# A change to a kernel

A Trainium2 kernel in raw Bass. Each change is traced through the code before it is run; then its result is given, and at the end why.

## The inputs

From the reference program:

~~~python
kernel_name = 'mk_seq_postln_d2_jaxref_r4_42e2cf'
~~~

The reference program's inputs, by name, type and shape:

~~~text
L0_attn_x: float32 [2, 1024, 512]
L0_attn_wq: float32 [512, 512]
L0_attn_wk: float32 [512, 128]
L0_attn_wv: float32 [512, 128]
L0_attn_wo: float32 [512, 512]
L0_ffn_w_fc: float32 [2048, 512]
L0_ffn_w_proj: float32 [512, 2048]
L1_attn_Wqk: float32 [512, 512]
L1_attn_bqk: float32 [512]
L1_attn_Wv: float32 [512, 512]
L1_attn_bv: float32 [512]
L1_attn_Wu: float32 [512, 512]
L1_attn_bu: float32 [512]
L1_attn_Wo: float32 [512, 512]
L1_attn_bo: float32 [512]
L1_attn_ln_g: float32 [512]
L1_attn_ln_b: float32 [512]
L1_ffn_gate_w: float32 [16, 512]
L1_ffn_w_gate_up: float32 [16, 512, 704]
L1_ffn_w_down: float32 [16, 352, 512]
L1_ffn_shared_gate_up: float32 [512, 1408]
L1_ffn_shared_down: float32 [704, 512]
~~~

## The kernel

This version passes the check below. Parts that the changes do not touch are left out, as marked.

~~~python
from contextlib import ExitStack
import numpy as np
import concourse.bass as bass
from concourse import mybir
P = 128
D = 512
KC = D // P
B, N = 2, 1024
NT = B * N // P
TB = N // P
HQ, HKV, HD = 32, 8, 16
GQ = HQ // HKV
KV = HKV * HD
FF = 4 * D
# ... lines 15 to 20 left out
STEPS = -(-(B * N * TOPK // GS + NE - 1) // LANES)
NG = LANES * STEPS
# ... lines 23 to 27 left out
F32, F16, BF16 = mybir.dt.float32, mybir.dt.float16, mybir.dt.bfloat16
# ... lines 29 to 31 left out
AX = mybir.AxisListType
def run_tiles(eng, n, stages):
    lag = max(l for l, _ in stages)
    def step(s, par):
        for l, fn in stages:
# ... lines 37 to 51 left out
    return sum(len(range(r, STEPS, STREAMS)) for r in range(s % STREAMS)) + s // STREAMS
def unrolled(n, stages):
    for s in range(n + max(lag for lag, _ in stages)):
        for lag, fn in stages:
            if 0 <= s - lag < n:
                fn(s - lag)
def after(eng, sem, count):
    if not isinstance(count, int) or count > 0:
        eng.wait_ge(sem, count)
class Phase:
    def __init__(self, nc, name):
        self.nc, self.name = nc, name
        self.ctx, self.sem_ctx, self.held = ExitStack(), ExitStack(), []
# ... lines 65 to 71 left out
            def _(pool):
                for s in self.held:
                    pool.sem_clear(s)
        self.sem_ctx.__exit__(*e)
        return self.ctx.__exit__(*e)
    def sb(self, name, shape, dt):
        return self.ctx.enter_context(self.nc.sbuf_tensor(f"{self.name}_{name}", shape, dt))
    def ps(self, name, shape, dt):
        return self.ctx.enter_context(self.nc.psum_tensor(f"{self.name}_{name}", shape, dt))
    def sem(self, name):
        self.held.append(self.sem_ctx.enter_context(self.nc.semaphore(f"{self.name}_{name}")))
        return self.held[-1]
    def sems(self, names):
        return [self.sem(n) for n in names.split()]
    def block(self):
        return self.nc.Block()
def products(pe, out, lhs_hi, lhs_lo, rhs_hi, rhs_lo, chunks):
    last = None
    for k in range(chunks):
        for n, (a, b) in enumerate(((lhs_hi, rhs_hi), (lhs_hi, rhs_lo), (lhs_lo, rhs_hi))):
            last = pe.matmul(out, a(k), b(k), start=(k == 0 and n == 0), stop=(k == chunks - 1 and n == 2))
    return last
def transpose_parts(pe, out, parts, m):
    for part in range(2):
        for k in range(out.shape[2]):
# ... lines 97 to 185 stand in the diff
                dve.scalar_tensor_tensor(m.wqkv_l[:, :, :], w_qkv[:, :, :], WS, m.wqkv_h[:, :, :],
                                         ALU.mult, ALU.subtract).then_inc(lo_done, 1)
# ... lines 188 to 212 stand in the diff
        t1 = [f.sb(f"t1{u}", [P, HQ + HKV, HD], F32) for u in range(2)]
        t2 = [f.sb(f"t2{u}", [P, HQ + HKV, HD], F32) for u in range(2)]
        rot = t1
        stack = [f.sb(f"stack{u}", [P, HB, 64], F16) for u in range(2)]
        pad = f.sb("pad", [P, 1], F32)
        ps_xt = [f.ps(f"ps_xt{u}", [P, 2, KC, P], F16) for u in range(2)]
        ps_qkv = f.ps("ps_qkv", [P, 1024], F32)
        ps_v = f.ps("ps_v", [P, 512], F32)
        ps_q = [f.ps(f"ps_q{u}", [P, 8, P], F16) for u in range(2)]
        ps_k = f.ps("ps_k", [P, 8, P], F16)
        xh_done, xl_done, xt_done, xt_evac, proj_done, v_done = f.sems(
            "xh_done xl_done xt_done xt_evac proj_done v_done")
# ... lines 225 to 231 stand in the diff
                    pe.wait_ge(xl_done, t + 1)
                    after(pe, xt_evac, t - 1)
                    transpose_parts(pe, ps_xt[u], x2[u], m).then_inc(xt_done, 1)
                def proj(t, u):
                    pe.wait_ge(xt_evac, t + 1)
                    after(pe, rope_done, t)
                    after(pe, v_done, t)
                    for at, size, out in ((0, D, ps_qkv[:, 0:D]), (D, KV, ps_qkv[:, D:D + KV]), (D + KV, KV, ps_v[:, 0:KV])):
                        last = products(pe, out, lambda k: xT[u][:, 0, k, :],
                                        lambda k: xT[u][:, 1, k, :], lambda k: m.wqkv_h[:, k, at:at + size],
                                        lambda k: m.wqkv_l[:, k, at:at + size], KC)
                    last.then_inc(proj_done, 1)
                def tr(t, u):
# ... lines 245 to 248 left out
                    after(pe, kevac, t)
                    for g, out in enumerate((ps_q[0], ps_q[1], ps_k)):
                        for r in range(8):
# ... lines 252 to 258 stand in the diff
                    after(act, xt_done, t - 1)
                    act.activation(x2[u][:, 0, :], m.X[:, t + b * TB, :], ACT.Copy).then_inc(xh_done, 1)
                def vals(t, u):
                    act.wait_ge(proj_done, t + 1)
                    act.activation(V[:, t, :, 0:HD], ps_v[:, 0:KV].rearrange(
                        "p (h d) -> p h d", d=HD), ACT.Copy, scale=1.0 / WS).then_inc(v_done, 1)
                def qhi(t, u):
                    act.wait_ge(rot_done, t + 1)
                    after(act, tr_done, t - 1)
                    for at in (0, 2 * HD):
                        last = act.activation(stack[u][:, 0:HQ, at:at + HD], rot[u][:, 0:HQ, :], ACT.Copy)
                    last.then_inc(qhi_done, 1)
                def evac(t, u):
                    act.wait_ge(tr_done, t + 1)
                    for g in range(2):
# ... lines 274 to 280 stand in the diff
                    dve.memset(stack[u][:, :, 3 * HD:64], 0.0).then_inc(halves, 1)
                dve.wait_ge(halves, 2)
                for u in range(2):
                    dve.memset(stack[u][:, HQ:HB, 3 * HD:3 * HD + 1], -1.0).then_inc(init_done, 1)
                dve.memset(V[:, :, :, HD + 1:32], 0.0)
                dve.memset(V[:, :, :, HD:HD + 1], 1.0).then_inc(init_done, 1)
                def xevac(t, u):
# ... lines 288 to 290 left out
                def rope(t, u):
# ... lines 292 to 295 left out
                    qk = ps_qkv[:, 0:D + KV].rearrange("p (h d) -> p h d", d=HD)
                    cos = m.rope[:, 0, t, :][:, None, :].to_broadcast([P, H, HD])
# ... lines 298 to 300 left out
                    sins = m.rope[:, 1, t, :].rearrange("p (i e) -> p i e", e=2)
# ... lines 302 to 305 left out
                def qlo(t, u):
                    dve.wait_ge(qhi_done, t + 1)
                    dve.tensor_tensor(stack[u][:, 0:HQ, HD:2 * HD], rot[u][:, 0:HQ, :], stack[u][:, 0:HQ, 0:HD],
                                      ALU.subtract).then_inc(qlo_done, 1)
# ... lines 310 to 316 stand in the diff
                def xlo(t, u):
                    pool.wait_ge(xh_done, t + 1)
                    after(pool, xt_done, t - 1)
                    pool.tensor_tensor(x2[u][:, 1, :], m.X[:, t + b * TB, :], x2[u][:, 0, :],
                                       ALU.subtract).then_inc(xl_done, 1)
                def rotate(t, u):
                    after(pool, tr_done, t - 1)
                    pool.wait_ge(rope_done, t + 1)
                    pool.tensor_tensor(rot[u][:, :, :], t1[u][:, :, :], t2[u][:, :, :], ALU.add).then_inc(rot_done, 1)
                def keys(t, u):
                    pool.wait_ge(rot_done, t + 1)
                    pool.tensor_tensor(pad[:, :], m.minus_half[:, :], m.minus_half[:, :], ALU.add)
                    k = rot[u][:, HQ:HQ + HKV, :]
                    blocks = stack[u][:, HQ:HB, :].rearrange("p (j c) d -> p j c d", c=2)
                    for c in range(2):
                        for at in (0, HD):
                            last = pool.tensor_copy(blocks[:, :, c, at:at + HD], k)
                    last.then_inc(khi_done, 1)
                    pool.wait_ge(khi_done, t + 1)
# ... lines 336 to 342 stand in the diff
        self.stats = [f.sb(f"{name}_stats{u}", [P, n, 6], F32) for u in range(2)]
        self.pad = f.sb(f"{name}_pad", [P, 1], F32)
        self.mv = [f.sb(f"{name}_mv{u}", [P, 2], F32) for u in range(2)]
        self.var = [f.sb(f"{name}_var{u}", [P, 1], F32) for u in range(2)]
        self.rstd = [f.sb(f"{name}_rstd{u}", [P, 1], F32) for u in range(2)]
        self.s_stats, self.s_mv, self.s_var, self.s_rstd, self.s_used = f.sems(
            f"{name}_stats {name}_mv {name}_var {name}_rstd {name}_used")
    def statistics(self, dve, x, t, u):
# ... lines 351 to 357 left out
        dve.tensor_scalar(self.var[u][:, :], self.mv[u][:, 1:2], self.eps, None, ALU.add).then_inc(self.s_var, 1)
# ... lines 359 to 363 left out
    def normalize(self, dve, out, x, t, u):
        dve.wait_ge(self.s_rstd, t + 1)
        dve.tensor_scalar(out, x, self.mv[u][:, 0:1], self.rstd[u][:, :], ALU.subtract, ALU.mult).then_inc(self.s_used, 1)
# ... lines 367 to 371 left out
        for at in range(0, HQ // 4, per):
# ... lines 373 to 377 left out
def attention_order():
# ... lines 379 to 390 left out
    last = [max(q for q, (y, _) in enumerate(QUADS) if y == x) for x in range(len(UNITS))]
    while ns < len(scores) or nt < 2 * len(QUADS) or nv < 2 * len(QUADS) or nc_ < len(UNITS) or nw < TB:
# ... lines 393 to 420 left out
        when, _, kind = min((max(w, pe), p, k) for w, p, k in ready)
# ... lines 422 to 463 left out
        if kind == "v":
# ... lines 465 to 468 left out
            if nv % 2 and nv // 2 == last[x]:
                act = max(act, v_end[nv]) + EXP
                o_end[x] = act
# ... lines 472 to 478 stand in the diff
    mask_q = m.masks16[:, 0, :][:, None, :]
    mask_k = m.masks16[:, 1, :][:, None, :]
    with Phase(nc, f"attn{b}") as f:
# ... lines 482 to 487 left out
        ps_s = f.ps("ps_s", [P, 4, 512], F32)
        ps_ot = ps_s[:, 1, :].bitcast(F16).rearrange("p (a k c) -> p a k c", a=2, k=KC)
        ps_t = f.ps("ps_t", [P, 3, 2, 256], F32)
        ps_o = f.ps("ps_o", [P, 512], F32)
        ring_done, ring_free, clear_done, top_done, mt_done = f.sems("ring_done ring_free clear_done top_done mt_done")
        mt_in = [f.sem(f"mt_in{u}") for u in range(2)]
        t_done, exp_done, v_done, o_evac, rec_done = f.sems("t_done exp_done v_done o_evac rec_done")
        o2 = [f.sb(f"o2{u}", [P, 2, D], F16) for u in range(2)]
        wT = [f.sb(f"wT{u}", [P, 2, KC, P], F16) for u in range(2)]
        r_ = [f.sb(f"r{u}", [P, D], F32) for u in range(2)]
# ... lines 498 to 503 stand in the diff
                for kind, *a in ORDER:
                    if kind == "s":
                        r, x, qt, c, at, per, n = a
                        pair = 8 * UNITS[x][1] + at
# ... lines 508 to 514 left out
                        for h in range(per):
                            for par in range(2):
                                s = slice(64 * par, 64 * par + 64)
                                last = pe.matmul(banks[par][:, h, :], QT[s, pair + h, qt * P:(qt + 1) * P],
# ... lines 519 to 541 left out
                    if kind == "v":
# ... lines 543 to 552 left out
                        last.then_inc(v_done, 1)
# ... lines 554 to 574 left out
            def _(act):
                for kind, *a in ORDER:
# ... lines 577 to 583 left out
                    if kind == "v":
# ... lines 585 to 587 left out
                        act.wait_ge(v_done, a[0] + 1)
                        after(act, ring_done, summed.get(x - 2, 0))
                        act.activation(oT[x % 2][:, :, :].rearrange("p a q -> p (a q)"), ps_o[:, :], ACT.Copy).then_inc(o_evac, 1)
                    if kind == "h":
# ... lines 592 to 594 left out
                        act.activation(o2[t % 2][:, 0, :], m.O[:, t, :], ACT.Copy).then_inc(oh_done, 1)
            @block.vector
            def _(dve):
# ... lines 598 to 600 left out
                for kind, *a in ORDER:
                    if kind == "s":
                        r, x, qt, c, at, per, n = a
                        dve.wait_ge(ring_done, r + 1)
                        dve.tensor_reduce(mx[x % 2][:, c, :, at:at + per],
                                          ps_s[:, 2 * (r % 2):2 * (r % 2) + 2, 0:per * n].rearrange("p e (h k) -> p e h k", k=n),
                                          AX.X, ALU.max).then_inc(ring_free, 1)
                        drained = r + 1
                    if kind == "m":
                        x, = a
                        dve.wait_ge(ring_free, drained)
                        rows = top[x % 2][:, 0:16].rearrange("p (e a) -> p e a", e=2)
                        if UNITS[x][0] >= 4:
                            dve.tensor_tensor(rows, mx[x % 2][:, 0], mx[x % 2][:, 1], ALU.max).then_inc(top_done, 1)
                        else:
                            dve.tensor_copy(rows, mx[x % 2][:, 0]).then_inc(top_done, 1)
# ... lines 617 to 638 left out
                    if kind == "w":
                        t, = a
                        dve.wait_ge(y_done, t + 1)
                        dve.scalar_tensor_tensor(r_[t % 2][:, :], ps_y, 1.0 / WS, m.X[:, t + b * TB, :],
                                                 ALU.mult, ALU.add).then_inc(r_done, 1)
                        dve.wait_ge(r_done, t + 1)
                        ln.statistics(dve, r_[t % 2][:, None, :], t, t % 2)
                    if kind == "n":
                        t, = a
# ... lines 648 to 653 stand in the diff
                        pool.wait_ge(oh_done, t + 1)
                        after(pool, ot_done, t - 1)
                        pool.tensor_tensor(o2[t % 2][:, 1, :], m.O[:, t, :], o2[t % 2][:, 0, :], ALU.subtract).then_inc(ol_done, 1)
                    if kind == "w":
# ... lines 658 to 669 stand in the diff
        self.g = [f.sb(f"{name}_g{u}", [P, 1], F32) for u in range(2)]
        self.limit = [f.sb(f"{name}_limit{u}", [P, 2], F32) for u in range(2)]
        self.s_max, self.s_limit, self.s_clipped = f.sems(f"{name}_max {name}_limit {name}_clipped")
    def apply(self, dve, x, t, u):
        dve.tensor_reduce(self.g[u][:, :], x, AX.X, ALU.max, apply_absolute_value=True).then_inc(self.s_max, 1)
        dve.wait_ge(self.s_max, t + 1)
        for n, sign in enumerate((1.0, -1.0)):
# ... lines 677 to 681 left out
def ternary_ffn(nc, m, d):
    NB = FF // D
    NK = FF // P
    with Phase(nc, "ffn") as f:
# ... lines 686 to 697 left out
        raw = [f.sb(f"raw{u}", [P, D], F32) for u in range(4)]
        raw_in = [f.sem(f"raw_in{u}") for u in range(4)]
        w1h_done, w1l_done = f.sems("w1h_done w1l_done")
        ln_x = LayerNorm(f, m, "lnx", 1e-6)
        sums = [f.sb(f"sums{u}", [P, NB], F32) for u in range(2)]
# ... lines 703 to 708 left out
        xh_done, xl_done, fc_done, gelu_done, back_done, shift_done, hn_done = f.sems(
            "xh_done xl_done fc_done gelu_done back_done shift_done hn_done")
        whole_done, square_done, var_done, rstd_done = f.sems("whole_done square_done var_done rstd_done")
        hh_done, hl_done, y_done, r_done = f.sems("hh_done hl_done y_done r_done")
        xt_in = [f.sem(f"xt_in{u}") for u in range(2)]
        ht_in = [[f.sem(f"ht_in{u}{part}") for part in range(2)] for u in range(2)]
        with f.block() as block:
            @block.sync
            def _(sp):
                def xt(t):
# ... lines 719 to 724 left out
                def ht(part):
                    def fn(t):
                        u = t % 2
                        sp.wait_ge(hl_done if part else hh_done, t + 1)
                        after(sp, y_done, t - 1)
                        sp.dma_start_transpose(out=hT[u][:, part, :, :], in_=h2[u][:, part, :]).then_inc(ht_in[u][part], 16)
                    return fn
                def next_layer(t):
# ... lines 733 to 735 left out
                    sp.dma_start(raw[t % 4][:, :], w[k * P:(k + 1) * P, :]).then_inc(raw_in[t % 4], 16)
                unrolled(NT, [(0, next_layer), (3, xt), (5, ht(0)), (5, ht(1))])
            @block.tensor
            def _(pe):
# ... lines 740 to 749 left out
                def proj(t):
                    u = t % 2
                    after(pe, r_done, t - 1)
                    for part in range(2):
                        pe.wait_ge(ht_in[u][part], 16 * (t // 2 + 1))
# ... lines 755 to 760 left out
            def _(act):
                def gelu(*banks):
                    def fn(t):
                        for n in banks:
                            act.wait_ge(fc_done, t * NB + n + 1)
                            act.activation(h[t % 2][:, n, :], ps_fc[n][:, :], ACT.Gelu, scale=m.gamma[:, 0:1],
                                           accum_out=sums[t % 2][:, n:n + 1]).then_inc(gelu_done, 1)
                    return fn
                def square(t):
# ... lines 770 to 772 left out
                    act.activation(hn[u][:, :], h[u][:, :, :].rearrange("p n k -> p (n k)"), ACT.Square,
                                   bias=back[u][:, :], accum_out=spread[u][:, :]).then_inc(square_done, 1)
                def xhi(t):
# ... lines 776 to 778 left out
                    act.activation(x2[u][:, 0, :], xn[u][:, :], ACT.Copy).then_inc(xh_done, 1)
                def hhi(t):
# ... lines 781 to 783 left out
                    act.activation(h2[u][:, 0, :], hn[u][:, :], ACT.Copy).then_inc(hh_done, 1)
# ... lines 785 to 795 left out
            def _(dve):
# ... lines 797 to 804 left out
                def xlo(t):
# ... lines 806 to 844 left out
            def _(pool):
                def h_root(t):
                    u = t % 2
                    after(pool, hn_done, t - 1)
                    pool.wait_ge(var_done, t + 1)
                    pool.tensor_tensor(rstd[u][:, :], var[u][:, :], m.minus_half[:, :], ALU.pow).then_inc(rstd_done, 1)
                    pool.wait_ge(back_done, t + 1)
                    pool.wait_ge(rstd_done, t + 1)
                    pool.tensor_tensor(shift[u][:, :], back[u][:, :], rstd[u][:, :], ALU.mult).then_inc(shift_done, 1)
                unrolled(NT, [(7, lambda t: ln_r.root(pool, t, t % 2)), (4, h_root), (0, lambda t: ln_x.root(pool, t, t % 2))])
# ... lines 855 to 858 left out
class ExpertSplit:
# ... lines 860 to 862 left out
        self.raw = [f.sb(f"sp_raw{u}", [P, 2 * FE], F32) for u in range(ring)]
        self.parts = [f.sb(f"sp_parts{u}", [P, 2 * 2 * FE], F16) for u in range(ring)]
        self.raw_in = [f.sem(f"sp_raw_in{u}") for u in range(ring)]
        self.stored = [f.sem(f"sp_stored{u}") for u in range(ring)]
        self.hi_done, self.lo_done = f.sems("sp_hi_done sp_lo_done")
# ... lines 868 to 872 left out
    def part(self, i, c):
        _, k, kd, rows, width = self.piece(i)
# ... lines 875 to 879 left out
    def load(self, sp, i):
        e, k, kd, rows, width = self.piece(i)
        after(sp, self.lo_done, i - self.ring + 1)
        raw = self.raw[i % self.ring][0:rows, 0:width]
        sem = self.raw_in[i % self.ring]
# ... lines 885 to 893 left out
    def store(self, sp, i):
        if i >= self.kept:
            return
        e, k, kd, _, width = self.piece(i)
        sp.wait_ge(self.lo_done, i + 1)
        table, at = (self.m.gate_d, k) if kd is None else (self.m.down_d, kd)
# ... lines 900 to 911 left out
    def high(self, act, i):
        u, turn = i % self.ring, i // self.ring
        _, _, _, rows, width = self.piece(i)
# ... lines 915 to 918 left out
    def low(self, dve, i):
        _, _, _, rows, width = self.piece(i)
# ... lines 921 to 923 left out
    def spread(self, fn, eng, tiles):
        def at(t):
# ... lines 926 to 935 left out
def linear_features(nc, m, d):
    with Phase(nc, "lin") as f:
# ... lines 938 to 951 left out
        k_done, v_done, u_done, kv_done, kt_done, kth_done, ktl_done, kvh_done, kvl_done = f.sems(
            "k_done v_done u_done kv_done kt_done kth_done ktl_done kvh_done kvl_done")
        split = ExpertSplit(f, m, d, 6, 0, LIN_EXPERTS, 0)
        with f.block() as block:
            @block.sync
            def _(sp):
                sp.wait_ge(b_zero, 1)
                for i, n in enumerate(("bqk", "bv", "bu", "bo")):
                    for row in (0, LO_ROW):
                        sp.dma_start(brow[row:row + 1, i, :], d[f"L1_attn_{n}"][None, :]).then_inc(b_in, 16)
                split.transfers(sp)
                for i, n in enumerate(("ln_g", "ln_b")):
                    sp.dma_start(m.ln_gb[:, i, :], d[f"L1_attn_{n}"][None, :].to_broadcast([P, D])).then_inc(m.gb_in, 16)
                split.wait_stored(sp)
            @block.tensor
            def _(pe):
                def xt(t):
# ... lines 969 to 1003 left out
            def _(act):
                def xhi(t):
# ... lines 1006 to 1036 left out
            def _(dve):
# ... lines 1038 to 1043 left out
                def xevac(t):
# ... lines 1045 to 1077 left out
            def _(pool):
                pool.memset(m.U[0:LO_ROW + 1, NT - 4:NT, :], 0.0).then_inc(b_zero, 1)
                pool.memset(m.ones_row[:, :], 1.0).then_inc(ones_done, 1)
                def xlo(t):
                    u = t % 2
                    pool.wait_ge(xh_done, t + 1)
                    after(pool, xt_done, t - 1)
                    pool.tensor_tensor(x2[u][:, 1, :], m.X[:, t, :], x2[u][:, 0, :], ALU.subtract).then_inc(xl_done, 1)
                def minus_one(t):
                    u = t % 2
                    pool.wait_ge(k1_done, t + 1)
                    pool.tensor_tensor(relu[u][:, :], e[u][:, :], m.ones[:, 0:1].to_broadcast([P, D]),
                                       ALU.subtract).then_inc(k_done, 1)
                unrolled(NT, [(0, xlo), (2, minus_one)])
def linear_output_and_route(nc, m, d):
    with Phase(nc, "out") as f:
# ... lines 1094 to 1115 left out
        with f.block() as block:
            @block.sync
            def _(sp):
                sp.dma_start(gate[:, :], d["L1_ffn_gate_w"]).then_inc(gate_in, 16)
                sp.dma_start(m.tables[:, :], d["consts"][:, TABLES + 32:CONST_COLS]).then_inc(tables_in, 16)
                def rows(t):
                    sp.wait_ge(xl_done, t + 1)
                    sp.dma_start(x2_rows[t], x2[t % 2][:, :, :].rearrange("p a n -> p (a n)")).then_inc(stored[t % 2], 16)
                unrolled(NT, [(0, split.spread(split.load, sp, NT)), (3, split.spread(split.store, sp, NT)), (5, rows)])
                split.wait_stored(sp)
                sp.wait_ge(tables_in, 16)
                for u in range(2):
                    sp.wait_ge(stored[u], 16 * NT // 2)
            @block.tensor
            def _(pe):
# ... lines 1131 to 1155 left out
                def xt(t):
# ... lines 1157 to 1172 left out
            def _(act):
# ... lines 1174 to 1187 left out
                def xhi(t):
# ... lines 1189 to 1193 left out
                def xevac(t):
# ... lines 1195 to 1234 left out
            def _(pool):
                def wlo(t):
                    u = t % 2
                    pool.wait_ge(wh_done, t + 1)
                    after(pool, wt_done, t - 1)
                    pool.tensor_tensor(w2[u][:, 1, :], w[u][:, :], w2[u][:, 0, :], ALU.subtract).then_inc(wl_done, 1)
                def xlo(t):
                    u = t % 2
                    pool.wait_ge(xh_done, t + 1)
                    after(pool, xt_done, t - 1)
                    after(pool, stored[u], 16 * (t // 2))
                    pool.tensor_tensor(x2[u][:, 1, :], m.X[:, t, :], x2[u][:, 0, :], ALU.subtract).then_inc(xl_done, 1)
                unrolled(NT, [(1, wlo), (0, lambda t: ln_q.root(pool, t, t % 2)),
                              (3, lambda t: ln_r.root(pool, t, t % 2)), (5, xlo)])
class SharedHalf:
# ... lines 1250 to 1269 left out
    def turn(self, pe, t):
        pe.wait_ge(self.hl_done, t + 1)
        after(pe, self.ht_evac, t)
        for part in range(2):
            for k, (at, size) in enumerate(FCH):
                last = pe.transpose(self.ps_h[0:size, part, k, :], self.h2[t % 2][:, part, at:at + size], self.m.ident16[:, :])
        last.then_inc(self.ht_done, 1)
# ... lines 1277 to 1280 left out
        for k, (_, size) in enumerate(FCH):
# ... lines 1282 to 1347 left out
            def _(sp):
                for c in range(NT // 2):
                    sp.wait_ge(ln.s_used, 2 * c + 2)
                    sp.dma_start(out_rows[:, 2 * c:2 * c + 2, :], m.X[:, 2 * c:2 * c + 2, :]).then_inc(out_done, 16)
                sp.wait_ge(out_done, 16 * NT // 2)
            @block.tensor
            def _(pe):
                unrolled(NT, [(3, lambda t: half.down(pe, t)), (2, lambda t: half.turn(pe, t)),
                              (0, lambda t: half.gate_up(pe, t))])
            @block.scalar
            def _(act):
                unrolled(NT, [(1, lambda t: half.high(act, t)), (2, lambda t: half.evacuate(act, t)),
                              (0, lambda t: half.tanh(act, t))])
# ... lines 1361 to 1377 left out
            def _(pool):
                def fetch(t):
                    if t == 0:
                        for u in range(2):
                            pool.wait_ge(m.y_out[u], 16 * ((STEPS + 1 - u) // 2))
                    for c in range(2):
                        after(pool, yg_used, 2 * t - 2)
                        pool.indirect_dma_start(yg[t % 2][:, c, :], None, m.y_d, bass.IndirectOffsetOnAxis(
                            ap=m.slot[:, c * NT + t:c * NT + t + 1], axis=0)).then_inc(yg_in[t % 2][c], 16)
                unrolled(NT, [(4, lambda t: ln.root(pool, t, t % 2)), (1, lambda t: half.low(pool, t)), (2, fetch)])
def dispatch(nc, m):
    NB = 2 * NT
    with Phase(nc, "disp") as f:
# ... lines 1391 to 1406 left out
        rows = f.sb("rows", [STEPS, P], F32)
# ... lines 1408 to 1410 left out
        total = f.sb("total", [P, NT], F32)
# ... lines 1412 to 1419 left out
        before = ps_pre[:, :].rearrange("p (b e) -> p b e", e=NE)
# ... lines 1421 to 1427 left out
        with f.block() as block:
            @block.vector
            def _(dve):
# ... lines 1431 to 1464 left out
                def bases():
                    total = incl[1]
# ... lines 1467 to 1511 left out
                for at in range(0, NG, 2 * NT):
                    size = min(2 * NT, NG - at)
# ... lines 1514 to 1519 left out
            def _(pe):
                def counts(t):
                    if t == 4:
                        pe.wait_ge(step, 2)
                        pe.wait_ge(hot_done, 1)
                        flat = hot16[:, :, :].rearrange("p b e -> p (b e)")
                        pe.matmul(ps_pre[:, :], earlier[:, :], flat, start=True, stop=True)
                        pe.matmul(ps_tot[:, :], ones16[:, :], flat, start=True, stop=True).then_inc(count_done, 1)
                def tokens(t):
                    if t == NT - 1:
                        pe.wait_ge(rows_in, 16)
                        pe.transpose(ps_pre[:, 0:STEPS], rows[:, :], m.ident[0:STEPS, 0:STEPS]).then_inc(tok_done, 1)
                unrolled(NT, [(3, lambda t: half.down(pe, t)), (2, lambda t: half.turn(pe, t)),
                              (0, lambda t: half.gate_up(pe, t)), (1, counts), (2, tokens)])
            @block.scalar
            def _(act):
                def exps(t):
                    if t == 0:
                        act.wait_ge(shifted_done, 1)
                        act.activation(e[:, :, :], shifted[:, :, :], ACT.Exp, scale=1.0 / WS).then_inc(exp_done, 1)
                unrolled(NT, [(1, lambda t: half.high(act, t)), (2, lambda t: half.evacuate(act, t)),
                              (0, lambda t: half.tanh(act, t)), (1, exps)])
            @block.sync
            def _(sp):
                sp.wait_ge(zeroed, 1)
                sp.dma_start(table, zero[:, :].rearrange("g (l r) -> g l r", l=LANES)).then_inc(zero_out, 16)
                sp.wait_ge(owners_done, 1)
                for s in range(STREAMS):
                    g = group_of(s)
                    e_ = sp.value_load(m.owner[0:1, g:g + 1], min_val=0, max_val=NE - 1)
                    for rows_, bufs, sem in ((gate_rows, m.wgate, m.g_in), (down_rows, m.wdown, m.d_in)):
                        sp.dma_start(bufs[0][s][:, :], rows_[bass.ds(e_, 1), :, :].rearrange("e p n -> p (e n)")).then_inc(sem[s], 16)
                sp.wait_ge(scattered, 16 * NB)
                sp.dma_start(rows[:, :].rearrange("g (l r) -> g l r", l=LANES), table).then_inc(rows_in, 16)
# ... lines 1554 to 1568 left out
def sparse_experts(nc, m, d):
    with Phase(nc, "sparse") as f:
# ... lines 1571 to 1581 left out
        x_in = m.x_in
# ... lines 1583 to 1591 left out
        with f.block() as block:
# ... lines 1593 to 1620 left out
            def _(pe):
                def xt(t):
# ... lines 1623 to 1647 left out
                def tr(t):
# ... lines 1649 to 1670 left out
            def _(act):
# ... lines 1672 to 1676 left out
                def hhi(t):
# ... lines 1678 to 1680 left out
                    act.activation(h2[u][:, 0, :], hid[u][:, :], ACT.Copy).then_inc(hh_done, 1)
                def hevac(t):
# ... lines 1683 to 1686 left out
                    act.activation(hT[u][LAST, :, 2, :], ps_h[LAST, :, 2, :], ACT.Copy).then_inc(ht_evac, 1)
                def yevac(t):
# ... lines 1689 to 1691 left out
                    act.activation(y[u][:, :], ps_y[u][:, :], ACT.Copy).then_inc(y_evac, 1)
# ... lines 1693 to 1697 left out
            def _(dve):
                def xevac(t):
# ... lines 1700 to 1703 left out
                def swiglu(t):
# ... lines 1705 to 1707 left out
                    dve.scalar_tensor_tensor(hid[u][:, :], th[u][:, :], 1.0, ps_g[u][0][:, :], ALU.add, ALU.mult).then_inc(a_done, 1)
# ... lines 1709 to 1712 left out
                def hlo(t):
# ... lines 1714 to 1716 left out
                    dve.tensor_tensor(h2[u][:, 1, :], hid[u][:, :], h2[u][:, 0, :], ALU.subtract).then_inc(hl_done, 1)
# ... lines 1718 to 1722 left out
            def _(pool):
                def gather(t):
                    if t < 2:
                        return
                    u = t % 2
                    g = group_of(t)
                    after(pool, xt_done, t - 1)
                    pool.indirect_dma_start(xg[u][:, :], None, m.x2_d,
                                            bass.IndirectOffsetOnAxis(ap=m.token[:, g:g + 1], axis=0)).then_inc(x_in[u], 16)
                unrolled(STEPS, [(0, gather)])
def linear_attention_and_route(nc, m, d):
    with ExitStack() as ctx:
        def sb(name, shape, dt):
            return ctx.enter_context(nc.sbuf_tensor(name, shape, dt))
# ... lines 1737 to 1740 left out
        m.gb_in = ctx.enter_context(nc.semaphore("gb_in"))
# ... lines 1742 to 1745 left out
def experts(nc, m, d, out):
    with ExitStack() as ctx:
        def sb(name, shape, dt):
            return ctx.enter_context(nc.sbuf_tensor(name, shape, dt))
# ... lines 1750 to 1760 left out
        m.scattered = ctx.enter_context(nc.semaphore("scattered"))
        m.x_in = [ctx.enter_context(nc.semaphore(f"x_in{u}")) for u in range(2)]
        m.yg_in = [[ctx.enter_context(nc.semaphore(f"yg_in{u}{c}")) for c in range(2)] for u in range(2)]
# ... lines 1764 to 1769 left out
        m.g_in = [ctx.enter_context(nc.semaphore(f"g_in{r}")) for r in range(STREAMS)]
        m.d_in = [ctx.enter_context(nc.semaphore(f"d_in{r}")) for r in range(STREAMS)]
        m.y_out = [ctx.enter_context(nc.semaphore(f"y_out{u}")) for u in range(2)]
# ... lines 1773 to 1786 left out
def build(nc, d, out):
    m = Memory()
    with ExitStack() as ctx:
        def sb(name, shape, dt):
            return ctx.enter_context(nc.sbuf_tensor(name, shape, dt))
        m.X = sb("X", [P, NT, D], F32)
# ... lines 1793 to 1795 left out
        m.rope = m.consts[:, 4 * P:4 * P + 2 * TB * HD].rearrange("p (a t d) -> p a t d", a=2, d=HD)
        m.select = m.consts[:, TABLES:TABLES + 32]
        m.ones = sb("ones", [P, P], F32)
        m.ident16 = sb("ident16", [P, P], F16)
        m.identb = sb("identb", [P, P], BF16)
# ... lines 1801 to 1806 stand in the diff
        m.ws_g = m.arena[:, 0:size_g].rearrange("p (c k n f) -> p c k n f", c=2, k=KC, n=2)
        m.ws_d = m.arena[:, size_g:size_g + size_d].rearrange("p (c k n) -> p c k n", c=2, k=3)
        with ExitStack() as layer0:
            def l0(name, shape, dt):
                return layer0.enter_context(nc.sbuf_tensor(name, shape, dt))
            m.wfcT = l0("wfcT", [P, KC, FF], F16)
            m.wprojT = l0("wprojT", [P, FF // P, D], F16)
            with ExitStack() as attn:
                def la(name, shape, dt):
                    return attn.enter_context(nc.sbuf_tensor(name, shape, dt))
                m.wqkv_h = la("wqkv_h", [P, KC, D + 2 * KV], F16)
                m.wqkv_l = la("wqkv_l", [P, KC, D + 2 * KV], F16)
                m.wo_h = la("wo_h", [P, KC, D], F16)
                m.wo_l = la("wo_l", [P, KC, D], F16)
                load_and_prepare(nc, m, d)
                with nc.sbuf_tensor("O", [P, TB, D], F32) as m.O:
                    QT = m.arena[:, :].rearrange("p (h n) -> p h n", n=N)
# ... lines 1824 to 1831 stand in the diff
        experts(nc, m, d, out)
_INS = ['L0_attn_x', 'L0_attn_wq', 'L0_attn_wk', 'L0_attn_wv', 'L0_attn_wo', 'L0_ffn_w_fc', 'L0_ffn_w_proj',
        'L1_attn_Wqk', 'L1_attn_bqk', 'L1_attn_Wv', 'L1_attn_bv', 'L1_attn_Wu', 'L1_attn_bu', 'L1_attn_Wo',
        'L1_attn_bo', 'L1_attn_ln_g', 'L1_attn_ln_b', 'L1_ffn_gate_w', 'L1_ffn_w_gate_up', 'L1_ffn_w_down',
        'L1_ffn_shared_gate_up', 'L1_ffn_shared_down']
def _small_tables():
    sizes = (32, NE, 8, NE * NE, 2 * NT, NT)
    return [(TABLES + sum(sizes[:i]), size) for i, size in enumerate(sizes)]
def _constants():
    c = np.zeros((P, CONST_COLS), np.float32)
    c[:, 0:P] = np.eye(P)
    rows, cols = np.arange(P)[:, None], np.arange(P)[None, :]
    c[:, P:2 * P] = np.where(cols > rows, -1e30, 0.0)
    c[:, 2 * P:3 * P] = np.where(rows > cols, -1e30, 0.0)
# ... lines 1846 to 1858 left out
    for (at, size), values in zip(_small_tables(), small):
# ... lines 1860 to 1879 left out
~~~

## The check

Each version is built for the chip and then run in the instruction-level simulator with its race detector on. The run must end, and the outputs must be finite and agree with the reference within bounds. A version can fail by a data race, a semaphore race, a deadlock, NaN or inf, wrong values, a read of memory that it has not written, or a refusal by the build. The simulator fills memory that was never written with NaN and refuses most reads of bytes that still belong to an earlier tile.

## Change 1, to the kernel above

~~~diff
--- before.py
+++ after.py
@@ -97,89 +97,38 @@
             last = pe.transpose(out[:, part, k, :], parts[:, part, k * P:(k + 1) * P], m.ident16[:, :])
     return last
 def load_and_prepare(nc, m, d):
-    NO = FF // P
-    NP_ = D // P
     with Phase(nc, "prep") as f:
-        w_fc = f.sb("w_fc", [P, NO, D], F32)
-        w_proj = f.sb("w_proj", [P, NP_, FF], F32)
-        t_fc = m.arena[:, 0:NO * D].rearrange("p (n k) -> p n k", k=D)
-        t_proj = m.arena[:, NO * D:NO * D + NP_ * FF].rearrange("p (n k) -> p n k", k=FF)
         w_qkv = f.sb("w_qkv", [P, KC, D + 2 * KV], F32)
         w_o = f.sb("w_o", [P, KC, D], F32)
-        part = f.sb("part", [P, 8], F32)
-        total = f.sb("total", [P, 2], F32)
-        thr = f.sb("thr", [P, 2, 2], F32)
-        ps_sum = f.ps("ps_sum", [P, 8], F32)
-        ps_t = [f.ps(f"ps_t{i}", [P, 1024], F16) for i in range(4)]
-        consts_in, x_in, wa_in = f.sems("consts_in x_in wa_in")
-        fc_in = [f.sem(f"fc_in{c}") for c in range(4)]
-        proj_in = [f.sem(f"proj_in{c}") for c in range(4)]
-        ident_done, hi_done, lo_done, abs_done, sum_done, tot_done, thr_done = f.sems(
-            "ident_done hi_done lo_done abs_done sum_done tot_done thr_done")
-        neg_done, tern_done, tr_done, evac_done = f.sems("neg_done tern_done tr_done evac_done")
-        fc_rows = d["L0_ffn_w_fc"].rearrange("(n p) k -> p n k", p=P)
-        proj_rows = d["L0_ffn_w_proj"].rearrange("(n p) k -> p n k", p=P)
-        C4 = NO // 4
-        def chunk(c):
-            if c < 4:
-                s = slice(c * C4, (c + 1) * C4)
-                return w_fc[:, s, :], t_fc[:, s, :], fc_in[c]
-            return w_proj[:, c - 4, :], t_proj[:, c - 4, :], proj_in[c - 4]
+        consts_in, wa_in, wo_in, first_in = f.sems("consts_in wa_in wo_in first_in")
+        ident_done, hi_done, lo_done = f.sems("ident_done hi_done lo_done")
+        rows = d["L0_attn_x"].rearrange("b (t p) n -> p (b t) n", p=P)
         with f.block() as block:
             @block.sync
             def _(sp):
                 sp.dma_start(m.consts[:, :], d["consts"][:, 0:TABLES + 32]).then_inc(consts_in, 16)
-                for c in range(4):
-                    sp.dma_start(w_fc[:, c * C4:(c + 1) * C4, :], fc_rows[:, c * C4:(c + 1) * C4, :]).then_inc(fc_in[c], 16)
-                for c in range(4):
-                    sp.dma_start(w_proj[:, c, :], proj_rows[:, c, :]).then_inc(proj_in[c], 16)
+                for t in range(0, TB, 4):
+                    sp.dma_start(m.X[:, t:t + 4, :], rows[:, t:t + 4, :]).then_inc(first_in, 16)
+                sp.dma_start(m.X[:, TB:NT, :], rows[:, TB:NT, :]).then_inc(m.later_in, 16)
+                sp.wait_ge(first_in, 32)
             @block.gpsimd
             def _(pool):
                 pool.memset(m.ones[:, :], 1.0).then_inc(ident_done, 1)
                 pool.memset(m.minus_half[:, :], -0.5)
             @block.scalar
             def _(act):
-                for n, (w, at, size) in enumerate((("wq", 0, D), ("wk", D, KV), ("wv", D + KV, KV))):
+                for w, at, size in (("wq", 0, D), ("wk", D, KV), ("wv", D + KV, KV)):
                     act.dma_start(w_qkv[:, :, at:at + size],
                                   d[f"L0_attn_{w}"].rearrange("(k p) n -> p k n", p=P)).then_inc(wa_in, 16)
-                act.dma_start(w_o[:, :, :], d["L0_attn_wo"].rearrange("(k p) n -> p k n", p=P)).then_inc(wa_in, 16)
-                act.dma_start(m.X[:, :, :], d["L0_attn_x"].rearrange("b (t p) n -> p (b t) n", p=P)).then_inc(x_in, 16)
+                act.dma_start(w_o[:, :, :], d["L0_attn_wo"].rearrange("(k p) n -> p k n", p=P)).then_inc(wo_in, 16)
                 act.wait_ge(consts_in, 16)
                 act.activation(m.ident16[:, :], m.ident, ACT.Copy).then_inc(ident_done, 1)
                 act.activation(m.masks16[:, :, :], m.masks, ACT.Copy).then_inc(ident_done, 1)
                 act.activation(m.identb[:, :], m.ident, ACT.Copy).then_inc(ident_done, 1)
-                act.wait_ge(wa_in, 64)
+                act.wait_ge(wa_in, 48)
                 act.activation(m.wqkv_h[:, :, :], w_qkv[:, :, :], ACT.Copy, scale=WS).then_inc(hi_done, 1)
+                act.wait_ge(wo_in, 16)
                 act.activation(m.wo_h[:, :, :], w_o[:, :, :], ACT.Copy, scale=WS).then_inc(hi_done, 1)
-                for c in range(8):
-                    src, junk, arrived = chunk(c)
-                    act.wait_ge(arrived, 16)
-                    act.activation(junk, src, ACT.Abs, accum_out=part[:, c:c + 1]).then_inc(abs_done, 1)
-                for g in range(16):
-                    act.wait_ge(tr_done, g + 1)
-                    dst = m.wfcT[:, g // 2, (g % 2) * 1024:(g % 2 + 1) * 1024] if g < 8 else \
-                        m.wprojT[:, 2 * (g - 8):2 * (g - 8) + 2, :].rearrange("p a n -> p (a n)")
-                    act.activation(dst, ps_t[g % 4][:, :], ACT.Copy).then_inc(evac_done, 1)
-                act.wait_ge(x_in, 16)
-            @block.tensor
-            def _(pe):
-                pe.wait_ge(ident_done, 4)
-                pe.wait_ge(abs_done, 8)
-                pe.matmul(ps_sum[:, :], m.ones[:, :], part[:, :], start=True, stop=True).then_inc(sum_done, 1)
-                for g in range(16):
-                    after(pe, evac_done, g - 3)
-                    if g < 8:
-                        pe.wait_ge(tern_done, 4 if g % 2 else 2)
-                    else:
-                        pe.wait_ge(tern_done, 8)
-                    for r in range(8):
-                        if g < 8:
-                            src = t_fc[:, (g % 2) * 8 + r, (g // 2) * P:(g // 2 + 1) * P]
-                        else:
-                            ic = 2 * (g - 8) + r // 4
-                            src = t_proj[:, r % 4, ic * P:(ic + 1) * P]
-                        last = pe.transpose(ps_t[g % 4][:, r * P:(r + 1) * P], src, m.ident16[:, :])
-                    last.then_inc(tr_done, 1)
             @block.vector
             def _(dve):
                 dve.wait_ge(hi_done, 1)
@@ -188,25 +137,21 @@
                 dve.wait_ge(hi_done, 2)
                 dve.scalar_tensor_tensor(m.wo_l[:, :, :], w_o[:, :, :], WS, m.wo_h[:, :, :],
                                          ALU.mult, ALU.subtract).then_inc(lo_done, 1)
-                dve.wait_ge(sum_done, 1)
-                dve.tensor_reduce(total[:, :], ps_sum[:, :].rearrange("p (w c) -> p w c", w=2), AX.X,
-                                  ALU.add).then_inc(tot_done, 1)
-                dve.wait_ge(tot_done, 1)
-                dve.tensor_scalar(m.gamma[:, :], total[:, :], 1.0 / (D * FF), None, ALU.mult).then_inc(thr_done, 1)
-                dve.tensor_scalar(thr[:, 0, :], total[:, :], 0.5 / (D * FF), 0.5e-6, ALU.mult,
-                                  ALU.add).then_inc(thr_done, 1)
-                dve.tensor_scalar(thr[:, 1, :], total[:, :], -0.5 / (D * FF), -0.5e-6, ALU.mult,
-                                  ALU.add).then_inc(thr_done, 1)
-                dve.wait_ge(thr_done, 3)
-                for c in range(8):
-                    src, dst, _ = chunk(c)
-                    w = c // 4
-                    dve.tensor_scalar(dst, src, thr[:, 1, w:w + 1], None, ALU.is_lt).then_inc(neg_done, 1)
-                    dve.wait_ge(neg_done, c + 1)
-                    dve.scalar_tensor_tensor(dst, src, thr[:, 0, w:w + 1], dst, ALU.is_gt,
-                                             ALU.subtract).then_inc(tern_done, 1)
-def project_qkv(nc, m, b, QT, KT, V):
+CHUNK = 2 * D
+CHUNKS = 2 * D * FF // (P * CHUNK)
+def ternary_rows(d, c):
+    if c < CHUNKS // 2:
+        return d["L0_ffn_w_fc"].rearrange("(c n p) k -> c p n k", n=2, p=P)[c]
+    c -= CHUNKS // 2
+    return d["L0_ffn_w_proj"].rearrange("(n p) (h k) -> n p h k", p=P, h=2)[c // 2, :, c % 2:c % 2 + 1, :]
+def ternary_columns(m, c):
+    if c < CHUNKS // 2:
+        return [m.wfcT[:, :, (2 * c + n) * P:(2 * c + n + 1) * P] for n in range(2)]
+    c -= CHUNKS // 2
+    return [m.wprojT[:, 8 * (c % 2):8 * (c % 2) + 8, (c // 2) * P:(c // 2 + 1) * P]]
+def project_qkv(nc, m, d, b, QT, KT, V):
     HB = HQ + 2 * HKV
+    of = lambda fn: (lambda t: fn(t, t % 2))
     with Phase(nc, f"qkv{b}") as f:
         x2 = [f.sb(f"x2{u}", [P, 2, D], F16) for u in range(2)]
         xT = [f.sb(f"xT{u}", [P, 2, KC, P], F16) for u in range(2)]
@@ -225,7 +170,21 @@
         rope_done, rot_done, qhi_done, qlo_done, khi_done, kst_done = f.sems(
             "rope_done rot_done qhi_done qlo_done khi_done kst_done")
         tr_done, qevac, kevac, init_done, halves = f.sems("tr_done qevac kevac init_done halves")
+        part = f.sb("part", [P, CHUNKS], F32)
+        total = f.sb("total", [P, 2], F32)
+        raw = m.wfcT[:, :, :].rearrange("p k n -> p (k n)").bitcast(F32).rearrange("p (u k) -> p u k", k=CHUNK)
+        raw_in = [f.sem(f"raw_in{u}") for u in range(4)]
+        abs_done, sum_done, tot_done = f.sems("abs_done sum_done tot_done")
         with f.block() as block:
+            @block.sync
+            def _(sp):
+                if b == 0:
+                    for c in range(CHUNKS):
+                        after(sp, abs_done, c - 3)
+                        rows = ternary_rows(d, c)
+                        sp.dma_start(raw[:, c % 4, :].rearrange("p (n k) -> p n k", n=rows.shape[1]), rows).then_inc(raw_in[c % 4], 16)
+                else:
+                    sp.wait_ge(m.later_in, 16)
             @block.tensor
             def _(pe):
                 def xt(t, u):
@@ -252,7 +211,12 @@
                             at = 2 * (8 * g + r)
                             last = pe.transpose(out[:, r, :], stack[u][:, at:at + 2, :], m.ident16[:, :])
                     last.then_inc(tr_done, 1)
-                run_tiles(pe, TB, [(1, xt), (2, proj), (3, tr)])
+                def sums(t, u):
+                    if b == 0 and t == TB - 1:
+                        pe.wait_ge(abs_done, CHUNKS)
+                        pe.wait_ge(v_done, TB)
+                        pe.matmul(ps_v[:, 0:CHUNKS], m.ones[:, :], part[:, :], start=True, stop=True).then_inc(sum_done, 1)
+                unrolled(TB, [(1, of(xt)), (2, of(proj)), (3, of(tr)), (3, of(sums))])
             @block.scalar
             def _(act):
                 def xhi(t, u):
@@ -274,7 +238,13 @@
                         last = act.activation(QT[:, 8 * g:8 * g + 8, bass.ds(t * P, P)], ps_q[g][:, :, :], ACT.Copy)
                     last.then_inc(qevac, 1)
                 act.wait_ge(init_done, 3)
-                run_tiles(act, TB, [(0, xhi), (2, vals), (2, qhi), (3, evac)])
+                def size(t, u):
+                    if b == 0:
+                        for c in range(t * CHUNKS // TB, (t + 1) * CHUNKS // TB):
+                            act.wait_ge(raw_in[c % 4], 16 * (c // 4 + 1))
+                            act.activation(raw[:, c % 4, :], raw[:, c % 4, :], ACT.Abs,
+                                           accum_out=part[:, c:c + 1]).then_inc(abs_done, 1)
+                unrolled(TB, [(0, of(xhi)), (2, of(vals)), (2, of(qhi)), (3, of(evac)), (1, of(size))])
             @block.vector
             def _(dve):
                 for u in range(2):
@@ -310,7 +280,16 @@
                 def evac(t, u):
                     dve.wait_ge(tr_done, t + 1)
                     dve.tensor_copy(KT[:, :, bass.ds(t * P, P)], ps_k[:, :, :]).then_inc(kevac, 1)
-                run_tiles(dve, TB, [(1, xevac), (2, rope), (2, qlo), (3, evac)])
+                def threshold(t, u):
+                    if b == 0 and t == TB - 1:
+                        dve.wait_ge(sum_done, 1)
+                        dve.tensor_reduce(total[:, :], ps_v[:, 0:CHUNKS].rearrange("p (w c) -> p w c", w=2), AX.X,
+                                          ALU.add).then_inc(tot_done, 1)
+                        dve.wait_ge(tot_done, 1)
+                        dve.tensor_scalar(m.gamma[:, :], total[:, :], 1.0 / (D * FF), None, ALU.mult)
+                        dve.tensor_scalar(m.thr[:, 0, :], total[:, :], 0.5 / (D * FF), 0.5e-6, ALU.mult, ALU.add)
+                        dve.tensor_scalar(m.thr[:, 1, :], total[:, :], -0.5 / (D * FF), -0.5e-6, ALU.mult, ALU.add)
+                unrolled(TB, [(1, of(xevac)), (2, of(rope)), (2, of(qlo)), (3, of(evac)), (3, of(threshold))])
             @block.gpsimd
             def _(pool):
                 pool.wait_ge(init_done, 3)
@@ -336,7 +315,7 @@
                     for c in range(2):
                         last = pool.tensor_tensor(blocks[:, :, c, 2 * HD:3 * HD], k, blocks[:, :, c, 0:HD], ALU.subtract)
                     last.then_inc(kst_done, 1)
-                run_tiles(pool, TB, [(0, xlo), (2, rotate), (2, keys)])
+                unrolled(TB, [(0, of(xlo)), (2, of(rotate)), (2, of(keys))])
 class LayerNorm:
     def __init__(self, f, m, name, eps, n=1):
         self.n, self.m, self.eps = n, m, eps
@@ -472,7 +451,7 @@
             nv, mode = nv + 1, "column"
     out.append(("n", TB - 1))
     return out
-def attend(nc, m, b, QT, KT, V):
+def attend(nc, m, d, b, QT, KT, V):
     ORDER = attention_order()
     summed = {e[2]: e[1] + 1 for e in ORDER if e[0] == "c"}
     scored = max(e[1] + 1 for e in ORDER if e[0] == "s")
@@ -498,6 +477,14 @@
         ps_y = ps_s[:, 3, :]
         oh_done, ol_done, ot_done, ot_evac, y_done, r_done = f.sems("oh_done ol_done ot_done ot_evac y_done r_done")
         ln = LayerNorm(f, m, "ln", 1e-5)
+        ternary = b == 0
+        if ternary:
+            raw = [f.sb(f"raw{u}", [P, CHUNK], F32) for u in range(2)]
+            tern = [f.sb(f"tern{u}", [P, CHUNK], F16) for u in range(2)]
+            raw_in = [f.sem(f"raw_in{u}") for u in range(2)]
+            turned = [f.sem(f"turned{u}") for u in range(2)]
+            neg_done, tern_done = f.sems("neg_done tern_done")
+            turns = [sum(len(ternary_columns(m, k)) for k in range(c % 2, c, 2)) for c in range(CHUNKS)]
         with f.block() as block:
             @block.tensor
             def _(pe):
@@ -648,6 +635,17 @@
                         ln.normalize(dve, m.X[:, t + b * TB, :], r_[t % 2][:, :], t, t % 2)
             @block.gpsimd
             def _(pool):
+                def chunk(c):
+                    u, w = c % 2, c // (CHUNKS // 2)
+                    pool.wait_ge(raw_in[u], 16 * (c // 2 + 1))
+                    after(pool, turned[u], 16 * turns[c])
+                    pool.tensor_scalar(tern[u][:, :], raw[u][:, :], m.thr[:, 1, w:w + 1], None, ALU.is_lt).then_inc(neg_done, 1)
+                    pool.tensor_scalar(raw[u][:, :], raw[u][:, :], m.thr[:, 0, w:w + 1], None, ALU.is_gt).then_inc(neg_done, 1)
+                    pool.wait_ge(neg_done, 2 * c + 2)
+                    pool.tensor_tensor(tern[u][:, :], raw[u][:, :], tern[u][:, :], ALU.subtract).then_inc(tern_done, 1)
+                if ternary:
+                    for c in range(CHUNKS):
+                        chunk(c)
                 for kind, *a in ORDER:
                     if kind == "h":
                         t, = a
@@ -658,12 +656,28 @@
                         ln.root(pool, a[0], a[0] % 2)
             @block.sync
             def _(sp):
+                def turn(sp, c):
+                    sp.wait_ge(tern_done, c + 1)
+                    columns = ternary_columns(m, c)
+                    for n, out in enumerate(columns):
+                        size = CHUNK // len(columns)
+                        sp.dma_start_transpose(out=out, in_=tern[c % 2][:, n * size:(n + 1) * size]).then_inc(turned[c % 2], 16)
                 for x, (qt, jg) in enumerate(UNITS):
                     sp.wait_ge(mt_done, x + 1)
                     for i in range(4):
                         at = qt * P + 32 * i
                         sp.dma_start(QT[3 * HD:P:64, 8 * jg:8 * jg + 8, at:at + 32],
                                      mT[x % 2][32 * i:32 * i + 16, :]).then_inc(mt_in[x % 2], 16)
+                    if ternary and x < CHUNKS:
+                        after(sp, tern_done, x - 1)
+                        rows = ternary_rows(d, x)
+                        sp.dma_start(raw[x % 2][:, :].rearrange("p (n k) -> p n k", n=rows.shape[1]), rows).then_inc(raw_in[x % 2], 16)
+                        if x:
+                            turn(sp, x - 1)
+                if ternary:
+                    turn(sp, CHUNKS - 1)
+                    for u in range(2):
+                        sp.wait_ge(turned[u], 16 * sum(len(ternary_columns(m, c)) for c in range(u, CHUNKS, 2)))
 class AbsmaxQuantizer:
     LIMIT = (128.0 - 1e-6) / 128.0
     def __init__(self, f, name):
@@ -1801,6 +1815,8 @@
         m.masks16 = sb("masks16", [P, 3, P], BF16)
         m.minus_half = sb("minus_half", [P, 1], F32)
         m.gamma = sb("gamma", [P, 2], F32)
+        m.thr = sb("thr", [P, 2, 2], F32)
+        m.later_in = ctx.enter_context(nc.semaphore("later_in"))
         m.arena = sb("arena", [P, 2 * 4 * KC * D], F16)
         m.w1 = m.arena[:, :].rearrange("p (i a k n) -> p i a k n", i=4, a=2, k=KC)
         size_g, size_d = 2 * KC * 2 * FE, 2 * 3 * D
@@ -1824,8 +1840,8 @@
                     with nc.sbuf_tensor("KT", [P, HKV, N], F16) as KT, \
                             nc.sbuf_tensor("V", [P, TB, HKV, 32], F32) as V:
                         for b in range(B):
-                            project_qkv(nc, m, b, QT, KT, V)
-                            attend(nc, m, b, QT, KT, V)
+                            project_qkv(nc, m, d, b, QT, KT, V)
+                            attend(nc, m, d, b, QT, KT, V)
             ternary_ffn(nc, m, d)
         m.gate_d = nc.dram_tensor("gate_d", (NE * P, 2 * KC * 2 * FE), F16, kind="Internal").ap()
         m.down_d = nc.dram_tensor("down_d", (NE * P, 2 * 3 * D), F16, kind="Internal").ap()
~~~

### Trace

1. Hunks in order.
 - `load_and_prepare`: ternary weight work, its PSUM and its `tensor` block go. `m.X` now loads from SP in two halves: tiles 0–7 on `first_in`, tiles 8–15 on `m.later_in`. `wo_in` is split from `wa_in`.
 - New `ternary_rows` and `ternary_columns`, with `CHUNK` = 1024 and `CHUNKS` = 2·512·2048/(128·1024) = 16.
 - `project_qkv`: `part`, `total`, `raw` (a view of `wfcT`), `raw_in`, `abs_done`, `sum_done`, `tot_done`. A sync block, `sums`, `size` and `threshold` are added, and `run_tiles` becomes `unrolled`.
 - `attend`: `raw`, `tern`, `turned`, `neg_done`, `tern_done`; Pool `chunk`, SP loads and transposes.
 - `build`: `m.thr`, `m.later_in`, new arguments.

2. Prep counts. `range(0, TB, 4)` with TB = 8 gives two DMAs, so `first_in` reaches 32, which is `sp.wait_ge(first_in, 32)`. `wa_in` has three DMAs, 48. `wo_in` has one, 16. `hi_done` still reaches 2 for DVE. The removed waits `sum_done`, `tern_done` and `x_in` go with their producers. `later_in` is incremented by 16 and not waited here, so that DMA may outlive the block. It is followed in step 7.

3. Raw ring in qkv0. `wfcT` is 4·2048 F16 = 16 KiB = 4 × 1024 F32, four slots. Is a slot refilled too early? At c = 4 SP waits `abs_done` ≥ 1, so chunk 0 has been read; at c = 15 it waits ≥ 12, so chunk 11, the same slot, has been read. ACT at t runs c = 2t, 2t+1 and waits `raw_in[c % 4]` at 16·(c//4+1): c = 0 gives 16, c = 7 gives 32, c = 15 gives 64. Each slot's next DMA is issued only after that slot's Abs, so no later increment can meet an earlier wait. Nothing else uses `wfcT` in this block. For the shapes, fc rows give [128, 2, 512] and proj rows give [128, 1, 1024]; both fill 1024 columns.

4. Sums and threshold. PE at t = 7 waits `abs_done` 16 and `v_done` 8, so ACT has finished with `ps_v` before the matmul writes columns 0–15. ACT issues `size(7)` at s = 8 and `vals(7)` at s = 9, neither waiting on `sum_done`. DVE waits `sum_done`, reduces 16 columns as 2×8, waits `tot_done`, then writes `gamma` and `thr`, which later phases read. The engine stages use the same lags as before; `size` and `sums` are last in their lists. There is no cycle in qkv0.

5. Ternary in attend0. SP loads chunk x at unit x after `tern_done` ≥ x−1, so chunk x−2 of the same slot is consumed. Pool's chunk c waits `raw_in[u]` at 16·(c//2+1), then writes `tern[u]` after `turned[u]` reaches 16·turns[c]: c = 2 gives 32 (two transposes of chunk 0), c = 15 gives 16·(4·2+3) = 176. `neg_done` at 2c+2 orders the subtraction behind both comparisons. The value is (raw > thr0) − (raw < thr1), as before. The second comparison overwrites `raw` in place after the first has read it; each Q7 core keeps its own 16 partitions and starts one instruction after its share of the previous one. The transpose is 2-byte, from SP, into SBUF: fc [128,512] into [128,4,128], proj [128,1024] into [128,8,128], with indices matching `wfcT[p,k,ff]` and `wprojT`. All printed transposes here come from SP, so the Trainium skill's PSUM-free DMA page raises no two-stream corruption. The final SP wait covers every transpose, u = 0: 16·12 = 192.

6. Can Pool deadlock, since all 16 chunks precede its `h` and `w` work? Chunk 15 is loaded at unit 15, after `mt_done` 16, which needs the last scores. If PE met an output tile before the last score, it would wait on `ol_done` behind chunk 15. `ps_ot` and `ps_y` lie in `ps_s` banks 1 and 3, and `scored` is computed as the end of all scores, which points to those tiles following the scores; the body of `attention_order` is left out, so this is not proved. SP's `turn(x-1)` waits only Pool's chunk x−1, whose raw load was issued one unit earlier. No cycle is shown. The space growth in attend is 2·4 + 2·2 = 12 KiB; the total cannot be formed.

7. Who orders the second half of `m.X`? Writer: `sp.dma_start(m.X[:, TB:NT, :], ...).then_inc(m.later_in, 16)` in prep. The first reader in qkv1 is ACT's `xhi(0)`, reading `m.X[:, 0 + 8, :]`. Its waits are `act.wait_ge(init_done, 3)` (three DVE memset increments) and `after(act, xt_done, -1)`, which emits nothing. Pool's `xlo(0)` waits `xh_done`, which comes from that same ACT read.
 The only wait on `later_in` is `sp.wait_ge(m.later_in, 16)`, in the else branch of the sync block of qkv1, thus on SP. It increments nothing, and ACT and Pool run beside SP in the same block. The end of that block is too late, and the blocks of prep, qkv0 and attend0 end without anyone waiting on it.

8. Does another completion cover it? Later SP loads in qkv0 signal `raw_in`, and ACT waits on them. The Trainium skill's DMA page says that completion is not FIFO per issuing engine and that the ordering an author has is the completion semaphore. That page also says a semaphore write lands after every earlier write from its SDMA engine, so on silicon the 16-engine `raw_in` loads probably imply the data. A detector following semaphores would not take that as an edge from `later_in`. In time the DMA is long finished, so values would come out right; the access is still unordered.

9. Weighing. Counts, shapes and transposes in qkv0 and attend0 close; the Pool order in step 6 stays probable but unseen. The one printed fault is that ACT and Pool in qkv1 read tiles 8–15 of `m.X` while only SP waits for their DMA. It is present on every schedule as an unordered pair. The forecast is a data race on `m.X` between the `later_in` DMA and `xhi` of the second batch, with some doubt whether queue order is credited.

Verdict before the run: it fails with a data race (chance of passing: 32 in 100).

### Result

The version passed the check. It also gave the right result on a Trainium2 chip.

## Why change 1 passed

A near version deadlocked:

~~~text
DeadlockException: Deadlock detected!
simulate(): machine quiescent with 17 timeline(s) still parked — deadlock:
  core 0 I-1393: parked on SemWait { wait: SyncWait { sync_type: semaphore, id: 138, ant_name: Some("attn0_mt_in1"), wait_mode: sem_ge_imm, wait_value: Some(128), wait_reg: None }, receive_overhead_ns: 12 }
  core 0 I-3759: parked on SemWait { wait: SyncWait { sync_type: semaphore, id: 139, ant_name: Some("attn0_t_done"), wait_mode: sem_ge_imm, wait_value: Some(17), wait_reg: None }, receive_overhead_ns: 4 }
[cut]
~~~

From that version to this one:

~~~diff
--- before.py
+++ after.py
@@ -485,5 +485,5 @@
             turned = [f.sem(f"turned{u}") for u in range(2)]
             neg_done, tern_done = f.sems("neg_done tern_done")
-            turns = [sum(len(ternary_columns(m, c)) for c in range(u, n, 2)) for n in range(CHUNKS + 1) for u in ((n + 1) % 2,)]
+            turns = [sum(len(ternary_columns(m, k)) for k in range(c % 2, c, 2)) for c in range(CHUNKS)]
         with f.block() as block:
             @block.tensor
~~~

The fragile place is Pool's reuse wait in `chunk`: `after(pool, turned[u], 16 * turns[c])`, with `u = c % 2`. The count may include only transposes of earlier chunks of the same parity. The passing line sums `range(c % 2, c, 2)`, so `turns[0]` and `turns[1]` are 0 and emit no wait, `turns[2]` is 2 and `turns[15]` is 11.

The near version used `u in ((n + 1) % 2,)`, the opposite parity. At c = 1 it sums chunk 0 and gives 2, so Pool waits for `turned[1]` ≥ 32. Only `turn(sp, 1)` first raises that semaphore, and it waits for `tern_done` ≥ 2, which chunk 1 produces. That is a cycle.

SP enters `turn(sp, 1)` at unit 2 and never reaches unit 3. Each unit adds 4·16 = 64 to its `mt_in`, so `attn0_mt_in1` stops at 64 while an instruction is parked on 128: the message fits. The parked `attn0_t_done` wait is likely downstream. The visible lines do not name the Pool wait; the code gives it. The deciding rule is from the code: a wait's count must be reachable from increments that do not depend on what the waiter issues after that wait.

The trace in hindsight. Step 8 went wrong. "A detector following semaphores would not take that as an edge from `later_in`" was assumed. The Trainium skill's DMA page says a semaphore increment lands only after every earlier write from that SDMA engine. The `m.X` load and the later `raw` loads all come from SP with 128 partitions outermost, hence on all 16 engines. In qkv0 ACT waits `act.wait_ge(raw_in[c % 4], 16 * (c // 4 + 1))` for every chunk, so the second half of `m.X` has landed before qkv1. Pool follows through `xh_done`. That this is why the checker accepted it is likely; no message says so. Step 7's "too late" SP wait is therefore not the only protection, and the passing version has no such fault. Step 8's "the access is still unordered" and step 9's "present on every schedule as an unordered pair" fall with it.

Step 5 counted `turns` correctly at c = 2 and c = 15, and the u = 0 total of 192. It skipped c = 1, the first slot-1 trip, where the near version locks; c = 2 yields 32 under both formulas.

To carry over. When a ring's reuse wait takes its count from a per-slot sum, evaluate it at the first trip of every slot. Before calling an SP load unordered, check whether a later full 16-engine SP load that the reader waits on already covers it.
